# A change to a kernel

A Trainium2 kernel in raw Bass. Each change is traced through the code before it is run; then its result is given, and at the end why.

## The inputs

From the reference program:

~~~python
kernel_name = 'mk_xattn_ffn_d1_seqx_r8_c3f5f6'
~~~

The reference program's inputs, by name, type and shape:

~~~text
x: float32 [4, 512, 128]
ctx_1024: float32 [4, 77, 128]
mask_BxS2_bf0: bool [4, 77]
L0_xattn_Wq: float32 [128, 128]
L0_xattn_bq: float32 [128]
L0_xattn_Wk: float32 [128, 128]
L0_xattn_bk: float32 [128]
L0_xattn_Wv: float32 [128, 128]
L0_xattn_bv: float32 [128]
L0_xattn_Wo: float32 [128, 128]
L0_xattn_bo: float32 [128]
L0_ffn_w_r1: float32 [128, 32]
L0_ffn_b_r1: float32 [32]
L0_ffn_w_r2: float32 [32, 8]
L0_ffn_b_r2: float32 [8]
L0_ffn_w_h1: float32 [128, 32]
L0_ffn_b_h1: float32 [32]
L0_ffn_w_h2: float32 [32, 1]
L0_ffn_b_h2: float32 [1]
L0_ffn_expert_w1: float32 [8, 256, 64]
L0_ffn_expert_b1: float32 [8, 64]
L0_ffn_expert_w2: float32 [8, 64, 384]
L0_ffn_expert_b2: float32 [8, 384]
L0_ffn_w_s1: float32 [256, 64]
L0_ffn_b_s1: float32 [64]
L0_ffn_w_s2: float32 [64, 384]
L0_ffn_b_s2: float32 [384]
L0_ffn_shared_weight: float32 []
L0_ffn_w_f1: float32 [128, 256]
L0_ffn_b_f1: float32 [256]
L0_ffn_w_f2: float32 [256, 128]
L0_ffn_b_f2: float32 [128]
L0_ffn_integration_weight: float32 [128]
L0_ffn_mu: float32 [128]
~~~

## The kernel

This version passes the check below. Parts that the changes do not touch are left out, as marked.

~~~python
from contextlib import ExitStack
import numpy as np
import concourse.bass as bass
from concourse import mybir
F32 = mybir.dt.float32
F32R = mybir.dt.float32r
BF16 = mybir.dt.bfloat16
U32 = mybir.dt.uint32
U8 = mybir.dt.uint8
ACT = mybir.ActivationFunctionType
ALU = mybir.AluOpType
AX_X = mybir.AxisListType.X
P = 128
B, S, D = 4, 512, 128
KL = 77
NH, DH = 16, 8
NG = 4
NS = 4
ROWS = 32
ONE_ROW = 3 * DH
NT = S // P
E, H = 8, 64
NK = E * H // P
NB = B
NEG = -float(2 ** 100)
EPS = 1e-5
DT = 0.1
SOFTPLUS_CAP = 40.0
EXP_LN, GELU_TANH = 6, 10
G_BANKS = 3
MASK_ROUNDED = (3, 5, 7, 8)
POOL_CLEARS = 8
C_IDENT, C_EXPERT, C_ONEHOT, C_LO_Q, C_LO_K, C_SPLIT1, C_SPLIT2, C_END = 0, 128, 132, 133, 134, 135, 136, 137
V_B1, V_BS1, V_BF1, V_BF2, V_MU, V_IW, V_BH1, V_BR1, V_BS2, V_END = 0, 4, 5, 7, 8, 9, 10, 11, 12, 16
# ... lines 35 to 41 left out
    part = p % ROWS // DH
# ... lines 43 to 47 left out
PLACES = {
# ... lines 49 to 58 left out
SETUP = {"selmax": ((None, None, -16.5, None), 0), "clear": ((None, None, -60, None), 0), "vecs": ((1.4, 1.8, None, None), 0), "prep": ((None, None, -37, None), 0), "cols": ((-36, -35, None, None), 0), "ctxT": ((-35.9, -34.9, None, None), 0),
         "kproj": ((-35, -32, -31.9, None), 0.01), "vproj": ((-16.4, None, -16.3, None), 0), "setup2": ((None, 2.5, 2.5, None), 0), "w2split": ((None, None, None, 0), 0), "w1split": ((None, None, None, 6), 0)}
FIRST_FFN = {("halves", 0, 0): (None, 63.5, None, 64), ("round", 0, 0): (None, None, 73.6, None), ("low", 0, 0): (None, None, None, 74), ("low", 0, 2): (None, None, None, 75), ("w1", 0, 0): (64.6, 65.2, None, None), ("mask", 0, 0): (None, None, 73.5, None),
             ("mask", 0, 1): (None, None, 79, None), ("w2", 0, 0): (76, None, None, None)}
STEP = 24
FFN_PLACES = {
# ... lines 65 to 75 left out
TAIL = (("h1", "f1a", "f1b"), ("h2", "f2"))
ENGINES = ("pe", "act", "dve", "pool")
STAGE_COUNT = {"q": NG, "S": NG * NT, "sc": NH, "exp": NH, "pv": NH, "bc": 4, "kproj": NG}
def engine_order(engine):
    e = ENGINES.index(engine)
    placed = []
    for table, batches in ((PLACES, B), (SETUP, 1)):
        for stage, (at, pitch) in table.items():
            if at[e] is not None:
                placed += [(at[e] + NH * b + pitch * k, (stage, b, k)) for b in range(batches) for k in range(STAGE_COUNT.get(stage, 1))]
    placed += [(at[e], key) for key, at in FIRST_FFN.items() if at[e] is not None]
    placed.sort(key=lambda item: item[0])
    order = [key for at, key in placed]
    placed = [(STEP * s + at[e], (stage, s, k)) for (stage, k), at in FFN_PLACES.items() if at[e] is not None for s in range(2 * NB)]
    placed = [(at, key) for at, key in placed if key not in order and (key[0] != "fin" or key[1] >= NB)]
    placed.sort(key=lambda item: item[0])
    return order + [key for at, key in placed]
def act_steps(stage, i, k):
    if stage in ("gt", "halves"):
        return 1 if i < NB else 2
    return {"ln1r": 2, "cols": 3, "vecs": 2, "clear": 0, "ctxT": 1, "kproj": 1, "setup2": 1, "xT": 1, "q": 1, "mT": 1, "exp": 1, "ev": 1, "o2r": 2,
            "x2T": 1, "r1": 1, "lge": 1, "bc": 1, "w1": NK + 1, "tail": 3 - k, "sp": 2}.get(stage, 0)
def dve_steps(stage, i, k):
    if stage == "mix":
        return (4, 3, 8)[k] if i < NB else (5, 4, 10)[k]
    if stage == "bc":
        return k % 2
    return {"ln1": 9, "ln1x": 8, "clear": 14, "prep": 10, "selmax": 1, "kproj": NS, "vproj": NG, "setup2": 11, "q": 1, "S": 1, "ev": 1, "norm": 2,
            "o": 10, "o2x": 8, "lg": 11, "lgx": 4, "round": 1, "mask": 2 * NK, "cap": 1, "tail": 2, "fin": 1}.get(stage, 0)
def pool_steps(stage, i, k):
    if stage == "halves":
        return 1 if i < NB else 2
    return {"xbo": 1, "w1split": 2, "lgx": 4, "w2split": 2, "low": NK if k < 2 else 1, "add": 2}.get(stage, 0)
def max_read(s, k):
    return 6 if (s, k) == (2 * NB - 1, 2) else 1
class Done:
    def __init__(self, order, steps, total=0):
        self.before, self.steps = {}, steps
        for stage in order:
            self.before[stage] = total
            total += steps(*stage)
    def __call__(self, stage, b, k=0, i=None):
        return self.before[(stage, b, k)] + (self.steps(stage, b, k) if i is None else i)
def bank_jobs(order):
    jobs, used, turn = {}, [0] * G_BANKS, 0
    for stage, b, k in order:
        if stage == "w1":
            keys = [("w1", b, j) for j in range(NK + 1)]
        elif stage == "tail":
            keys = [(j, b) for j in TAIL[k]]
        elif stage in ("cols", "vecs", "ctxT", "kproj", "vproj", "xT", "q", "mT", "S", "o", "x2T", "r1", "lg", "bc", "fin"):
# ... lines 127 to 135 left out
def xattn_moe_kernel(nc, x, ctx, mask, Wq, bq, Wk, bk, Wv, bv, Wo, bo, w_r1, b_r1, w_r2, b_r2, w_h1, b_h1,
# ... lines 137 to 140 left out
    act_at, dve_at = Done(order["act"], act_steps), Done(order["dve"], dve_steps)
    pool_at = Done(order["pool"], pool_steps, POOL_CLEARS + 1)
    with ExitStack() as stack:
        def sb(name, shape, dt=F32):
            return stack.enter_context(nc.sbuf_tensor(name, shape, dt))
        def sem(name):
            return stack.enter_context(nc.semaphore(name))
        cst = sb("cst", [P, C_END])
        ident = cst[:, C_IDENT:C_IDENT + P]
# ... lines 150 to 152 left out
        x_tok = sb("x_tok", [P, B, NT, D])
# ... lines 154 to 161 left out
        KB = sb("KB", [P, B, NG, NS, KL], F32R)
        VB = sb("VB", [P, B, NS, NG, ROWS])
        OB = sb("OB", [P, NG, ROWS])
        ctx_tok = sb("ctx_tok", [P, B, D])
        ctxT = sb("ctxT", [P, B * KL])
# ... lines 167 to 172 left out
        qk_cols = sb("qk_cols", [P, 2, NG])
# ... lines 174 to 180 left out
        mT = sb("mT", [P, 2, S], F32R)
        PT = sb("PT", [P, 3, S])
# ... lines 183 to 196 left out
        cols = sb("cols", [P, V_END])
        half = sb("half", [P, 6])
# ... lines 199 to 206 left out
        wf1_sb = sb("wf1_sb", [P, 2 * D])
        wf2_sb = sb("wf2_sb", [P, 2, D])
        wh1_sb = sb("wh1_sb", [P, P])
        wh2_col = sb("wh2_col", [P, 1])
        wh2_sb = sb("wh2_sb", [P, P])
        xT = sb("xT", [P, NB, S])
        Wb = sb("Wb", [P, 2, NB, S])
        Ib = sb("Ib", [P, 2, NB, S], BF16)
        OH = sb("OH", [P, 2, NB, S], BF16)
# ... lines 216 to 222 left out
        mask_hi = qs[:].rearrange("p u g s -> p (u g) s")
# ... lines 224 to 227 left out
        st_b, st_g = [flat[0][:, 0, :], xnT[:, 1, :]], [flat[1][:, u, :] for u in range(2)]
        st_a = [t[:].rearrange("p g j r -> p (g j r)") for t in (WqA, WkA)]
        acc_g, acc_a = oT[:, 0, :], xnT[:, 0, :]
        nerr, tmp = ctx_tok[:].rearrange("p b d -> p (b d)"), W_att[:].rearrange("p w d -> p (w d)")
        x_hi, x_lo = (sel_max[:].rearrange("p h k -> p (h k)")[:, i * S:(i + 1) * S] for i in range(2))
        v_hi, v_lo = taken[:, 1, :], mT[:, 0, :]
        xnext, hh = oT[:, 1, :], flat[0][:, 1, :]
        fh = diag_w[:].rearrange("p u t d -> p u (t d)")
        th, rf, zf = rden, PT[:, 0, :], PT[:, 1, :]
        bank = [stack.enter_context(nc.psum_tensor(f"bank{i}", [P, 512], F32)) for i in range(8)]
        G = bank[0:3]
        ST = bank[3:6]
        NUM, DEN = bank[6], bank[7]
        CT = [[bank[3], bank[4], bank[5]], [bank[6], bank[7], bank[2]]]
# ... lines 242 to 244 left out
        out_done = sem("out_done")
        act_done, dve_done, pool_done = sem("act_done"), sem("dve_done"), sem("pool_done")
# ... lines 247 to 249 left out
        N_VEC, N_ATT, N_CTX, N_PROJ, N_FFN = 11, 5, 1, 5, 18
        def chunks(s):
            return 2 if s < NB else 3
        def chunk_order(s, k):
            return [0, 1, 2][:chunks(s)] if k < 2 or s == 2 * NB - 1 else [1, 2, 0] if s >= NB else [1, 0]
        def chunk_no(s, k, q):
            if k == 2 and q < chunks(s):
                q = chunk_order(s, k).index(q)
            return sum(3 * chunks(i) for i in range(s)) + k * chunks(s) + q
        def read_by(key):
            kind, b, *k = key
            if kind in ("cols", "vecs", "ctxT", "xT", "mT", "x2T", "r1", "bc"):
                return act_done, act_at(*key)
            if kind in ("kproj", "vproj", "q", "S", "fin"):
                return dve_done, dve_at(*key)
            if kind in ("o", "lg"):
                return dve_done, dve_at(kind, b, 0, 1)
            if kind == "w1":
                return act_done, act_at("w1", b, 0, k[0] + 1)
            part = int(kind in TAIL[1])
            return act_done, act_at("tail", b, part, TAIL[part].index(kind) + 1)
        before = {}
# ... lines 272 to 275 left out
        splits = [("kproj", 0, g) for g in range(NG)] + [("q", b, g) for b in range(B) for g in range(NG)]
        def await_product(eng, key):
            i, n = jobs[key]
            eng.wait_ge(bank_full[i], n + 1)
            return G[i]
        @block.sync
        def _(sp):
            def load(dst, src, signal):
                with nc.allow_non_contiguous_dma(reason="small parameters"):
                    sp.dma_start(dst, src).then_inc(signal, 16)
            def row(v):
                return v.rearrange("(a n) -> a n", a=1)
            load(x_tok[:, 0], x[0].rearrange("(t p) d -> p t d", p=P), x_in[0])
            load(cst[:], consts, const_in)
            load(ctx_tok[0:KL], ctx.rearrange("b k d -> k b d"), ctx_in)
            load(Wk_sb, Wk, attw_in)
            load(Wq_sb, Wq, attw_in)
            load(qk_rows[0:NG], bq.rearrange("(j g d) -> g j d", j=NS, g=NG), attw_in)
            load(qk_rows[NG:2 * NG], bk.rearrange("(j g d) -> g j d", j=NS, g=NG), attw_in)
            load(mask_words[:], row(mask), attw_in)
            load(Wv_sb, Wv, proj_in)
            load(bv_row[:], bv.partition_broadcast(KL), proj_in)
            load(Wo_sb, Wo, proj_in)
            load(bo_row[:], bo.partition_broadcast(P), proj_in)
            load(br2_row[:], b_r2.partition_broadcast(P), proj_in)
            load(x_tok[:, 1], x[1].rearrange("(t p) d -> p t d", p=P), x_in[1])
            sp.wait_ge(pool_done, 4)
            load(vec_rows[V_B1:V_B1 + 4, :], e_b1.rearrange("(k e) h -> k (e h)", e=2), vec_in)
            load(vec_rows[V_BS1:V_BS1 + 1, 0:H], row(b_s1), vec_in)
            load(vec_rows[V_BS1:V_BS1 + 1, H:P], row(b_s1), vec_in)
            load(vec_rows[V_BF1:V_BF1 + 2, :], b_f1.rearrange("(a n) -> a n", a=2), vec_in)
            load(vec_rows[V_BF2:V_BF2 + 1, :], row(b_f2), vec_in)
            load(vec_rows[V_MU:V_MU + 1, :], row(mu), vec_in)
            load(vec_rows[V_IW:V_IW + 1, :], row(iw), vec_in)
            load(vec_rows[V_BH1:V_BH1 + 1, 0:D // 4], row(b_h1), vec_in)
            load(vec_rows[V_BR1:V_BR1 + 1, 0:D // 4], row(b_r1), vec_in)
            load(vec_rows[V_BS2:V_BS2 + 3, :], b_s2.rearrange("(a n) -> a n", a=3), vec_in)
            load(shw[:, 0:1], shared_weight.partition_broadcast(P), vec_in)
            for b in range(2, B):
                load(x_tok[:, b], x[b].rearrange("(t p) d -> p t d", p=P), x_in[b])
            load(w_r1_sb[:], w_r1, ffnw_in)
            load(w_r2_sb[:], w_r2, ffnw_in)
            for f in range(2):
                load(w1_in[:, f, 0:NK].rearrange("c j (e h) -> c (j e) h", e=2), e_w1.rearrange("e (f c) h -> f c e h", f=2)[f], ffnw_in)
                for r in range(2):
                    load(w1_in[:, f, NK, r * H:(r + 1) * H], w_s1.rearrange("(f c) h -> f c h", f=2)[f], ffnw_in)
            load(w2_in[:, 0:NK], e_w2.rearrange("(k e) h o -> (e h) k o", e=2), ffnw_in)
            load(w2_in[0:H, NK], w_s2, ffnw_in)
            for r in range(3):
                load(b2_rep[r * E:(r + 1) * E], e_b2, ffnw_in)
            load(wf1_sb[:], w_f1, ffnw_in)
            load(wf2_sb[:], w_f2.rearrange("(a c) n -> c a n", a=2), ffnw_in)
            load(wh1_sb[:, 0:D // 4], w_h1, ffnw_in)
            load(wh2_col[0:D // 4], w_h2, ffnw_in)
            load(bh2[:], b_h2.partition_broadcast(P), ffnw_in)
            for b in range(B):
                sp.wait_ge(dve_done, dve_at("fin", NB + b))
                sp.dma_start(out[b].rearrange("(t p) d -> p t d", p=P), x_tok[:, b]).then_inc(out_done, 16)
            sp.wait_ge(out_done, 16 * B)
        @block.gpsimd
        def _(pool):
            n = [0]
            def step(ins):
                ins.then_inc(pool_done, 1)
                n[0] += 1
                if n[0] > 1:
                    pool.wait_ge(pool_done, n[0] - 1)
            def clears():
                tiles = [vec_rows[:], w2_in[:, NK], wh1_sb[:], wh2_col[:], VB[:], m_tok[:], PT[:], b2_s[:]]
                assert len(tiles) == POOL_CLEARS
                for t in tiles:
                    step(pool.memset(t, 0.0))
                pool.wait_ge(const_in, 16)
                step(pool.tensor_copy(ident_bf[:], ident))
            clears()
            for stage, b, k in order["pool"]:
# ... lines 352 to 366 left out
                elif stage == "low" and k < 2:
# ... lines 368 to 371 left out
                    for j in range(NK):
                        pool.wait_ge(dve_done, dve_at("mask", b, k, MASK_ROUNDED[j]))
                        step(pool.tensor_tensor(mask_lo[:, k * NK + j, :], masked[:, j, :], mask_hi[:, k * NK + j, :].bitcast(F32), ALU.subtract))
                elif stage == "low":
                    pool.wait_ge(dve_done, dve_at("round", b))
                    if b > 0:
                        pool.wait_ge(stream_full, chunk_no(b - 1, 1, 0))
                    step(pool.tensor_tensor(shared_lo, hid[:, NK, :], shared_hi[:].bitcast(F32), ALU.subtract))
                elif stage == "add":
                    u = (3 * b + k) % 2
                    pool.wait_ge(dve_done, dve_at("mix", b, k))
                    step(pool.tensor_tensor(acc_a, acc_a, st_b[u] if b < NB else st_a[u], ALU.add))
                    step(pool.tensor_tensor(acc_g, acc_g, st_g[u] if b < NB else st_b[u], ALU.add))
                elif stage == "xbo":
                    pool.wait_ge(proj_in, 16 * N_PROJ)
                    pool.wait_ge(dve_done, dve_at("ln1x", b))
                    step(pool.tensor_tensor(x_tok[:, b], x_tok[:, b], bo_row[:].unsqueeze(1).to_broadcast([P, NT, D]), ALU.add))
                elif stage == "lgx":
                    pool.wait_ge(dve_done, dve_at("lgx", b))
                    if b > 0:
                        pool.wait_ge(act_done, act_at("bc", b - 1, 3))
                    eye = ident.unsqueeze(1).to_broadcast([P, NT, P])
                    for slot in range(2):
# ... lines 395 to 399 left out
        def _(pe):
            def open_bank(key):
                if key in before:
                    pe.wait_ge(*read_by(before[key]))
                return G[jobs[key][0]]
            def full(key, last):
                last.then_inc(bank_full[jobs[key][0]], 1)
            def ffn_stage(stage, s, k):
# ... lines 408 to 420 left out
                elif stage == "w2":
# ... lines 422 to 437 left out
                    for q in chunk_order(s, k):
# ... lines 439 to 448 left out
                        if k > 0 and q == chunk_order(s, k)[0]:
                            pe.wait_ge(pool_done, pool_at("low", s, k - 1))
                        for j, hi, lo in units:
                            last = pe.matmul(t[:], lhsT=w2_hi[:, j, o:o + D], rhs=lo, start=False, stop=(j == units[-1][0]))
                        last.then_inc(stream_full, 1)
                elif stage == "tail" and k == 0:
                    pe.wait_ge(dve_done, dve_at("mix", s, 2))
                    t = open_bank(("h1", s))
                    full(("h1", s), pe.matmul(t[:], lhsT=wh1_sb[:], rhs=xnext, start=True, stop=True))
                    for a, name in enumerate(("f1a", "f1b")):
                        t = open_bank((name, s))
                        full((name, s), pe.matmul(t[:], lhsT=wf1_sb[:, a * D:(a + 1) * D], rhs=xnext, start=True, stop=True))
                elif stage == "tail":
                    t = open_bank(("h2", s))
                    pe.wait_ge(act_done, act_at("tail", s, 0, 1))
                    full(("h2", s), pe.matmul(t[:], lhsT=wh2_sb[:], rhs=hh, start=True, stop=True))
                    t = open_bank(("f2", s))
                    for a in range(2):
                        pe.wait_ge(act_done, act_at("tail", s, 0, 2 + a))
                        last = pe.matmul(t[:], lhsT=wf2_sb[:, a, :], rhs=fh[:, a, :], start=(a == 0), stop=(a == 1))
                    full(("f2", s), last)
                elif stage == "fin":
                    t = open_bank((stage, s, 0))
                    pe.wait_ge(dve_done, dve_at("tail", s, 1))
                    for i in range(NT):
                        last = pe.transpose(t[:, i * P:(i + 1) * P], zf[:, i * P:(i + 1) * P], ident)
                    full((stage, s, 0), last)
            for stage, b, k in order["pe"]:
                if (stage, b, k) in jobs and stage in PLACES | SETUP:
                    t = open_bank((stage, b, k))
                if stage == "cols":
                    pe.wait_ge(dve_done, dve_at("prep", 0))
                    pe.wait_ge(const_in, 16)
                    full((stage, b, k), pe.transpose(t[:, 0:2 * NG], qk_arr[:].rearrange("p j r -> p (j r)"), ident[0:2 * NG, 0:2 * NG]))
# ... lines 483 to 501 left out
                elif stage == "xT":
                    pe.wait_ge(dve_done, dve_at("ln1x", b))
                    for i in range(NT):
                        last = pe.transpose(t[:, i * P:(i + 1) * P], xn[:, 0, i, :], ident)
                    full((stage, b, k), last)
                elif stage == "q":
                    pe.wait_ge(act_done, act_at("xT", b))
                    full((stage, b, k), pe.matmul(t[:], lhsT=WqA[:, k], rhs=xnT[:, b % 2, :], start=True, stop=True))
                elif stage == "S":
                    g, i = k // NT, k % NT
                    if b == 0 and k == 0:
                        pe.wait_ge(dve_done, dve_at("kproj", 0, NG - 1))
                    if i == 0:
                        pe.wait_ge(dve_done, dve_at("q", b, g))
# ... lines 516 to 574 left out
        def _(act):
            n = [0]
            def step(ins):
                ins.then_inc(act_done, 1)
                n[0] += 1
                if n[0] > 1:
                    act.wait_ge(act_done, n[0] - 1)
            def settle():
                act.wait_ge(act_done, n[0])
            def rstd(r):
                step(act.activation(rs[:, r, 0, :], rs[:, r, 3, :], ACT.Ln))
                settle()
                step(act.activation(rs[:, r, 1, :], rs[:, r, 0, :], ACT.Exp, scale=-0.5))
            loaded = [None]
            def functions(chosen):
                if loaded[0] != chosen:
                    act.add_instruction(mybir.InstLoadActFuncSet(name=nc.get_next_instruction_name(), act_func_set_id=chosen, ins=[], outs=[]))
                    loaded[0] = chosen
# ... lines 593 to 595 left out
            for stage, b, k in order["act"]:
# ... lines 597 to 617 left out
                elif stage in ("kproj", "q"):
                    t = await_product(act, (stage, b, k))
                    use = splits.index((stage, b, k))
                    if use >= 2:
# ... lines 622 to 626 left out
                elif stage == "xT":
                    t = await_product(act, (stage, b, k))
                    if b >= 2:
                        await_product(act, ("q", b - 2, NG - 1))
                    step(act.activation(xnT[:, b % 2, :], t[:], ACT.Copy))
                elif stage == "ev":
                    act.wait_ge(pv_done, NH * (b + 1))
                    if b >= 2:
                        await_product(act, ("o", b - 2, 0))
                    step(act.activation(oT[:, b % 2, :], NUM[:], ACT.Copy))
                elif stage == "mT":
                    t = await_product(act, (stage, b, k))
                    if b >= 2:
                        act.wait_ge(scores_full, NH * (b - 1))
# ... lines 641 to 678 left out
                elif stage == "w1":
                    s = b
                    if s > 0:
                        act.wait_ge(dve_done, dve_at("mask", s - 1, 1))
                        act.wait_ge(pool_done, pool_at("low", s - 1, 2))
                    else:
                        act.wait_ge(pool_done, pool_at("w2split", 0))
                    for j in range(NK + 1):
                        t = await_product(act, (stage, s, j))
                        step(act.activation(hid[:, j, :], t[:], ACT.Gelu, bias=cols[:, V_B1 + j:V_B1 + j + 1]))
                elif stage == "tail" and k == 0:
                    s = b
                    if s > 0:
                        await_product(act, ("f2", s - 1))
                    t = await_product(act, ("h1", s))
                    step(act.activation(hh, t[:], ACT.Gelu, bias=cols[:, V_BH1:V_BH1 + 1]))
                    for a, name in enumerate(("f1a", "f1b")):
                        t = await_product(act, (name, s))
                        step(act.activation(fh[:, a, :], t[:], ACT.Gelu, bias=cols[:, V_BF1 + a:V_BF1 + a + 1]))
                elif stage == "tail":
                    s = b
                    if s > 0:
                        act.wait_ge(dve_done, dve_at("tail", s - 1, 1))
                    t = await_product(act, ("h2", s))
                    step(act.activation(th[:], t[:], ACT.Tanh, bias=half[:, 2:3], scale=0.5))
                    t = await_product(act, ("f2", s))
                    step(act.activation(rf, t[:], ACT.Identity, bias=cols[:, V_BF2:V_BF2 + 1]))
                elif stage == "gt":
                    s, u = b, (3 * b + k) % 2
                    if 3 * s + k >= 2:
                        act.wait_ge(dve_done, dve_at("mix", (3 * s + k - 2) // 3, (3 * s + k - 2) % 3))
                    if k == 0 and s > 0:
                        act.wait_ge(pool_done, pool_at("add", s - 1, 1))
                    act.wait_ge(stream_full, chunk_no(s, k, 1) + 1)
                    step(act.activation(st_g[u], CT[u][1][:], ACT.Tanh, scale=0.5, **({"bias": half[:, 1:2]} if k == 0 else {})))
# ... lines 714 to 716 left out
                elif stage == "sp":
                    u = (3 * b + k) % 2
                    act.wait_ge(dve_done, dve_at("cap", b, k))
                    step(act.activation(st_b[u], st_b[u], ACT.Exp))
                    settle()
                    step(act.activation(st_b[u], st_b[u], ACT.Ln, bias=1.0))
# ... lines 723 to 725 left out
        def _(dve):
            n = [0]
            def step(ins):
                ins.then_inc(dve_done, 1)
                n[0] += 1
                if n[0] > 1:
                    dve.wait_ge(dve_done, n[0] - 1)
            def settle():
                dve.wait_ge(dve_done, n[0])
            def row_stats(r, src):
                for t in range(NT):
                    step(dve.bn_stats(stats[:, r, t, :], src[:, t, :]))
                settle()
                for t in range(NT):
                    step(dve.bn_aggr(mv[:, r, t, :], stats[:, r, t, :]))
                settle()
                step(dve.tensor_scalar(rs[:, r, 3, :], mv[:, r, :, 1], EPS, None, ALU.add))
# ... lines 743 to 755 left out
            for stage, b, k in order["dve"]:
# ... lines 757 to 786 left out
                elif stage in ("kproj", "q"):
                    t = await_product(dve, (stage, b, k))
                    dve.wait_ge(act_done, act_at(stage, b, k))
                    high = taken[:, splits.index((stage, b, k)) % 2, :].bitcast(F32)
                    if stage == "q":
                        if b >= 2:
                            dve.wait_ge(scores_full, NH * (b - 2) + NS * (k + 1))
                        step(dve.scalar_tensor_tensor(qs[:, b % 2, k, :], t[:], qk_cols[:, 0, k:k + 1], high, ALU.add, ALU.subtract))
                    else:
                        for j in range(NS):
                            r = slice(ROWS * j, ROWS * (j + 1))
                            step(dve.scalar_tensor_tensor(
                                KB[r, :, k, j, :], t[r, 0:B * KL].rearrange("p (b k) -> p b k", b=B), qk_cols[r, 1, k:k + 1],
                                high[r, 0:B * KL].rearrange("p (b k) -> p b k", b=B), ALU.add, ALU.subtract))
                elif stage == "vproj":
                    t = await_product(dve, (stage, b, k))
                    dve.wait_ge(pool_done, POOL_CLEARS)
                    for g in range(NG):
                        step(dve.tensor_tensor(
# ... lines 806 to 896 left out
                    def rounded(j):
                        step(dve.tensor_copy(mask_hi[:, k * NK + j, :], masked[:, j, :]))
# ... lines 899 to 906 left out
                elif stage == "cap":
                    u = (3 * b + k) % 2
                    dve.wait_ge(stream_full, chunk_no(b, k, 0) + 1)
                    if k == 0:
                        if b > 0:
                            dve.wait_ge(pool_done, pool_at("add", b - 1, 1))
                        step(dve.tensor_scalar(st_b[u], CT[u][0][:], cols[:, V_BS2 + 1:V_BS2 + 2], SOFTPLUS_CAP, ALU.add, ALU.min))
                    else:
                        step(dve.tensor_scalar(st_b[u], CT[u][0][:], SOFTPLUS_CAP, None, ALU.min))
                elif stage == "mix":
# ... lines 917 to 922 left out
                    if k == 0:
                        dve.wait_ge(act_done, act_at("sp", s, k))
                        step(dve.scalar_tensor_tensor(beta, CT[u][0][:], bias, beta, ALU.add, ALU.max))
                        step(dve.tensor_scalar(nerr, xT[:, c, :], -1.0, cols[:, V_MU:V_MU + 1], ALU.mult, ALU.add))
# ... lines 927 to 936 left out
                    elif not second:
# ... lines 938 to 944 left out
                        if k == 2:
                            dve.wait_ge(pool_done, pool_at("add", s, 1))
                            step(dve.tensor_tensor(acc_a, acc_a, beta, ALU.add))
                            step(dve.tensor_tensor(acc_g, acc_g, gate, ALU.add))
# ... lines 949 to 952 left out
                    else:
                        def softplus():
                            dve.wait_ge(act_done, act_at("sp", s, k))
                            step(dve.tensor_tensor(beta, CT[u][0][:], beta, ALU.max))
# ... lines 957 to 962 left out
                        if k == 2:
                            dve.wait_ge(pool_done, pool_at("add", s, 1))
                            settle()
                            step(dve.tensor_tensor(acc_a, acc_a, alpha, ALU.add))
# ... lines 967 to 972 left out
                        settle()
                        step(dve.tensor_tensor(beta, gate, beta, ALU.mult))
                        if k == 2:
                            settle()
                            step(dve.tensor_tensor(acc_g, acc_g, beta, ALU.add))
                            settle()
                            step(dve.scalar_tensor_tensor(acc_g, acc_g, DT / 2, nerr, ALU.mult, ALU.mult))
                            settle()
                            step(dve.tensor_tensor(xnext, acc_g, acc_a, ALU.add))
                elif stage == "tail":
                    s, c = b, b % NB
                    dve.wait_ge(act_done, act_at("tail", s, 1))
                    settle()
                    step(dve.scalar_tensor_tensor(tmp, th[:], 1.0, rf, ALU.add, ALU.mult))
                    settle()
                    step(dve.scalar_tensor_tensor(xT[:, c, :] if s < NB else zf, tmp, half[:, 3:4], xT[:, c, :], ALU.mult, ALU.add))
                elif stage == "fin":
                    c = b % NB
                    t = await_product(dve, (stage, b, k))
                    step(dve.tensor_tensor(x_tok[:, c].rearrange("p t d -> p (t d)"), t[:], x_tok[:, c].rearrange("p t d -> p (t d)"), ALU.add))
                if (stage, b, k) in dve_at.before:
                    assert n[0] == dve_at(stage, b, k), (stage, b, k, n[0], dve_at(stage, b, k))
INPUTS = ["x", "ctx_1024", "mask_BxS2_bf0", "L0_xattn_Wq", "L0_xattn_bq", "L0_xattn_Wk", "L0_xattn_bk", "L0_xattn_Wv",
# ... lines 996 to 1000 left out
def kernel(**inputs):
# ... lines 1002 to 1005 left out
    for name in INPUTS + ["shape_constants"]:
# ... lines 1007 to 1012 left out
        args.append(nc.dram_tensor(f"in_{name}_dram", a.shape, mybir.dt.from_np(a.dtype), kind="ExternalInput").ap())
    args.append(nc.dram_tensor("out_0_dram", (B, S, D), F32, kind="ExternalOutput").ap())
# ... lines 1015 to 1018 left out
~~~

## The check

Each version is built for the chip and then run in the instruction-level simulator with its race detector on. The run must end, and the outputs must be finite and agree with the reference within bounds. A version can fail by a data race, a semaphore race, a deadlock, NaN or inf, wrong values, a read of memory that it has not written, or a refusal by the build. The simulator fills memory that was never written with NaN and refuses most reads of bytes that still belong to an earlier tile.

## Change 1, to the kernel above

~~~diff
--- before.py
+++ after.py
@@ -57,7 +57,7 @@
     "lge": ((None, 28.6, None, None), 0), "lgx": ((None, None, 29.6, 30), 0), "bc": ((32, 32.6, 33, None), 1),
 }
 SETUP = {"selmax": ((None, None, -16.5, None), 0), "clear": ((None, None, -60, None), 0), "vecs": ((1.4, 1.8, None, None), 0), "prep": ((None, None, -37, None), 0), "cols": ((-36, -35, None, None), 0), "ctxT": ((-35.9, -34.9, None, None), 0),
-         "kproj": ((-35, -32, -31.9, None), 0.01), "vproj": ((-16.4, None, -16.3, None), 0), "setup2": ((None, 2.5, 2.5, None), 0), "w2split": ((None, None, None, 0), 0), "w1split": ((None, None, None, 6), 0)}
+         "kput": ((None, -31.7, None, None), 0.01), "kproj": ((-35, -32, -31.9, None), 0.01), "vproj": ((-16.4, None, -16.3, None), 0), "setup2": ((None, 2.5, 2.5, None), 0), "w2split": ((None, None, None, 0), 0), "w1split": ((None, None, None, 6), 0)}
 FIRST_FFN = {("halves", 0, 0): (None, 63.5, None, 64), ("round", 0, 0): (None, None, 73.6, None), ("low", 0, 0): (None, None, None, 74), ("low", 0, 2): (None, None, None, 75), ("w1", 0, 0): (64.6, 65.2, None, None), ("mask", 0, 0): (None, None, 73.5, None),
              ("mask", 0, 1): (None, None, 79, None), ("w2", 0, 0): (76, None, None, None)}
 STEP = 24
@@ -75,7 +75,7 @@
 }
 TAIL = (("h1", "f1a", "f1b"), ("h2", "f2"))
 ENGINES = ("pe", "act", "dve", "pool")
-STAGE_COUNT = {"q": NG, "S": NG * NT, "sc": NH, "exp": NH, "pv": NH, "bc": 4, "kproj": NG}
+STAGE_COUNT = {"q": NG, "S": NG * NT, "sc": NH, "exp": NH, "pv": NH, "bc": 4, "kproj": NG, "kput": NG}
 def engine_order(engine):
     e = ENGINES.index(engine)
     placed = []
@@ -91,23 +91,33 @@
     placed.sort(key=lambda item: item[0])
     return order + [key for at, key in placed]
 def act_steps(stage, i, k):
+    if (stage, k) == ("sp", 2):
+        return 2 * len(parts(i))
+    if stage == "tail":
+        return len(TAIL[k]) * len(parts(i))
     if stage in ("gt", "halves"):
         return 1 if i < NB else 2
-    return {"ln1r": 2, "cols": 3, "vecs": 2, "clear": 0, "ctxT": 1, "kproj": 1, "setup2": 1, "xT": 1, "q": 1, "mT": 1, "exp": 1, "ev": 1, "o2r": 2,
-            "x2T": 1, "r1": 1, "lge": 1, "bc": 1, "w1": NK + 1, "tail": 3 - k, "sp": 2}.get(stage, 0)
+    return {"ln1r": 2, "cols": 3, "vecs": 2, "ctxT": 1, "kput": 2, "kproj": 1, "setup2": 1, "xT": 1, "q": 1, "mT": 1, "exp": 1, "ev": 1, "o2r": 2,
+            "x2T": 1, "r1": 1, "lge": 1, "bc": 1, "w1": NK + 1, "sp": 2}.get(stage, 0)
 def dve_steps(stage, i, k):
     if stage == "mix":
-        return (4, 3, 8)[k] if i < NB else (5, 4, 10)[k]
+        return (4, 3, 8)[k] if i < NB else (5, 4, 5 + 5 * len(parts(i)))[k]
+    if (stage, k) == ("cap", 2) or stage == "fin":
+        return len(parts(i))
+    if stage == "tail":
+        return 2 * len(parts(i))
     if stage == "bc":
         return k % 2
-    return {"ln1": 9, "ln1x": 8, "clear": 14, "prep": 10, "selmax": 1, "kproj": NS, "vproj": NG, "setup2": 11, "q": 1, "S": 1, "ev": 1, "norm": 2,
-            "o": 10, "o2x": 8, "lg": 11, "lgx": 4, "round": 1, "mask": 2 * NK, "cap": 1, "tail": 2, "fin": 1}.get(stage, 0)
+    return {"ln1": 9, "ln1x": 8, "clear": 14, "prep": 10, "selmax": 1, "kproj": 3, "vproj": NG, "setup2": 11, "q": 1, "S": 1, "ev": 1, "norm": 2,
+            "o": 10, "o2x": 8, "lg": 11, "lgx": 4, "round": 1, "mask": 2 * NK, "cap": 1}.get(stage, 0)
 def pool_steps(stage, i, k):
     if stage == "halves":
         return 1 if i < NB else 2
     return {"xbo": 1, "w1split": 2, "lgx": 4, "w2split": 2, "low": NK if k < 2 else 1, "add": 2}.get(stage, 0)
 def max_read(s, k):
     return 6 if (s, k) == (2 * NB - 1, 2) else 1
+def parts(s):
+    return [slice(0, S)] if s < 2 * NB - 1 else [slice(0, S // 2), slice(S // 2, S)]
 class Done:
     def __init__(self, order, steps, total=0):
         self.before, self.steps = {}, steps
@@ -122,8 +132,10 @@
         if stage == "w1":
             keys = [("w1", b, j) for j in range(NK + 1)]
         elif stage == "tail":
-            keys = [(j, b) for j in TAIL[k]]
-        elif stage in ("cols", "vecs", "ctxT", "kproj", "vproj", "xT", "q", "mT", "S", "o", "x2T", "r1", "lg", "bc", "fin"):
+            keys = [(j, b, h) for h in range(len(parts(b))) for j in TAIL[k]]
+        elif stage == "fin":
+            keys = [("fin", b, h) for h in range(len(parts(b)))]
+        elif stage in ("cols", "vecs", "ctxT", "kproj", "vproj", "xT", "q", "mT", "S", "o", "x2T", "r1", "lg", "bc"):
             keys = [(stage, b, k)]
         else:
             keys = []
@@ -220,6 +232,7 @@
         w1_in = staged[:, 0:2 * (NK + 1) * P].rearrange("p (f j n) -> p f j n", f=2, j=NK + 1)
         b2_rep = staged[0:3 * E, 3 * S:3 * S + 3 * D]
         shared_hi = sb("shared_hi", [P, S], F32R)
+        keys_split = Wb[:].rearrange("p u b s -> p (u b s)")[:, 0:2 * B * KL].rearrange("p (i b k) -> p i b k", i=2, b=B)
         mask_hi = qs[:].rearrange("p u g s -> p (u g) s")
         mask_lo = KB[:].rearrange("p b g j k -> p (b g j k)")[:, 0:2 * NK * S].rearrange("p (u s) -> p u s", s=S)
         shared_lo = taken[:, 0, :]
@@ -260,14 +273,16 @@
             kind, b, *k = key
             if kind in ("cols", "vecs", "ctxT", "xT", "mT", "x2T", "r1", "bc"):
                 return act_done, act_at(*key)
-            if kind in ("kproj", "vproj", "q", "S", "fin"):
+            if kind in ("kproj", "vproj", "q", "S"):
                 return dve_done, dve_at(*key)
+            if kind == "fin":
+                return dve_done, dve_at("fin", b, 0, k[0] + 1)
             if kind in ("o", "lg"):
                 return dve_done, dve_at(kind, b, 0, 1)
             if kind == "w1":
                 return act_done, act_at("w1", b, 0, k[0] + 1)
             part = int(kind in TAIL[1])
-            return act_done, act_at("tail", b, part, TAIL[part].index(kind) + 1)
+            return act_done, act_at("tail", b, part, k[0] * len(TAIL[part]) + TAIL[part].index(kind) + 1)
         before = {}
         for key, (i, n) in jobs.items():
             if n:
@@ -329,9 +344,12 @@
             load(wh2_col[0:D // 4], w_h2, ffnw_in)
             load(bh2[:], b_h2.partition_broadcast(P), ffnw_in)
             for b in range(B):
-                sp.wait_ge(dve_done, dve_at("fin", NB + b))
-                sp.dma_start(out[b].rearrange("(t p) d -> p t d", p=P), x_tok[:, b]).then_inc(out_done, 16)
-            sp.wait_ge(out_done, 16 * B)
+                cut = parts(NB + b)
+                for h, part in enumerate(cut):
+                    sp.wait_ge(dve_done, dve_at("fin", NB + b, 0, h + 1))
+                    tiles = slice(part.start // P, part.stop // P)
+                    sp.dma_start(out[b].rearrange("(t p) d -> p t d", p=P)[:, tiles], x_tok[:, b, tiles]).then_inc(out_done, 16)
+            sp.wait_ge(out_done, 16 * sum(len(parts(NB + b)) for b in range(B)))
         @block.gpsimd
         def _(pool):
             n = [0]
@@ -452,27 +470,28 @@
                             last = pe.matmul(t[:], lhsT=w2_hi[:, j, o:o + D], rhs=lo, start=False, stop=(j == units[-1][0]))
                         last.then_inc(stream_full, 1)
                 elif stage == "tail" and k == 0:
-                    pe.wait_ge(dve_done, dve_at("mix", s, 2))
-                    t = open_bank(("h1", s))
-                    full(("h1", s), pe.matmul(t[:], lhsT=wh1_sb[:], rhs=xnext, start=True, stop=True))
-                    for a, name in enumerate(("f1a", "f1b")):
-                        t = open_bank((name, s))
-                        full((name, s), pe.matmul(t[:], lhsT=wf1_sb[:, a * D:(a + 1) * D], rhs=xnext, start=True, stop=True))
+                    for h, part in enumerate(parts(s)):
+                        pe.wait_ge(dve_done, dve_at("mix", s, 2) - len(parts(s)) + h + 1)
+                        for name, lhsT in (("h1", wh1_sb[:]), ("f1a", wf1_sb[:, 0:D]), ("f1b", wf1_sb[:, D:2 * D])):
+                            t = open_bank((name, s, h))
+                            full((name, s, h), pe.matmul(t[:, part], lhsT=lhsT, rhs=xnext[:, part], start=True, stop=True))
                 elif stage == "tail":
-                    t = open_bank(("h2", s))
-                    pe.wait_ge(act_done, act_at("tail", s, 0, 1))
-                    full(("h2", s), pe.matmul(t[:], lhsT=wh2_sb[:], rhs=hh, start=True, stop=True))
-                    t = open_bank(("f2", s))
-                    for a in range(2):
-                        pe.wait_ge(act_done, act_at("tail", s, 0, 2 + a))
-                        last = pe.matmul(t[:], lhsT=wf2_sb[:, a, :], rhs=fh[:, a, :], start=(a == 0), stop=(a == 1))
-                    full(("f2", s), last)
+                    for h, part in enumerate(parts(s)):
+                        t = open_bank(("h2", s, h))
+                        pe.wait_ge(act_done, act_at("tail", s, 0, 3 * h + 1))
+                        full(("h2", s, h), pe.matmul(t[:, part], lhsT=wh2_sb[:], rhs=hh[:, part], start=True, stop=True))
+                        t = open_bank(("f2", s, h))
+                        for a in range(2):
+                            pe.wait_ge(act_done, act_at("tail", s, 0, 3 * h + 2 + a))
+                            last = pe.matmul(t[:, part], lhsT=wf2_sb[:, a, :], rhs=fh[:, a, part], start=(a == 0), stop=(a == 1))
+                        full(("f2", s, h), last)
                 elif stage == "fin":
-                    t = open_bank((stage, s, 0))
-                    pe.wait_ge(dve_done, dve_at("tail", s, 1))
-                    for i in range(NT):
-                        last = pe.transpose(t[:, i * P:(i + 1) * P], zf[:, i * P:(i + 1) * P], ident)
-                    full((stage, s, 0), last)
+                    for h, part in enumerate(parts(s)):
+                        t = open_bank((stage, s, h))
+                        pe.wait_ge(dve_done, dve_at("tail", s, 1, len(parts(s)) + h + 1))
+                        for i in range(part.start, part.stop, P):
+                            last = pe.transpose(t[:, i:i + P], zf[:, i:i + P], ident)
+                        full((stage, s, h), last)
             for stage, b, k in order["pe"]:
                 if (stage, b, k) in jobs and stage in PLACES | SETUP:
                     t = open_bank((stage, b, k))
@@ -511,6 +530,7 @@
                     g, i = k // NT, k % NT
                     if b == 0 and k == 0:
                         pe.wait_ge(dve_done, dve_at("kproj", 0, NG - 1))
+                        pe.wait_ge(act_done, act_at("kput", 0, NG - 1))
                     if i == 0:
                         pe.wait_ge(dve_done, dve_at("q", b, g))
                     full((stage, b, k), pe.matmul(t[:, 0:NS * KL], lhsT=qs[:, b % 2, g, i * P:(i + 1) * P],
@@ -624,6 +644,11 @@
                     c, width = (C_LO_Q, C_LO_K)[w], (S, B * KL)[w]
                     step(act.activation(taken[:, use % 2, 0:width], t[:, 0:width], ACT.Identity,
                                         bias=qk_taken[:, w, k:k + 1], scale=cst[:, c:c + 1]))
+                elif stage == "kput":
+                    act.wait_ge(dve_done, dve_at("kproj", 0, k, 1))
+                    for j in (0, 1):
+                        r = slice(ROWS * j, ROWS * (j + 1))
+                        step(act.activation(KB[r, :, k, j, :], keys_split[r, k % 2], ACT.Copy))
                 elif stage == "xT":
                     t = await_product(act, (stage, b, k))
                     if b >= 2:
@@ -689,20 +714,22 @@
                 elif stage == "tail" and k == 0:
                     s = b
                     if s > 0:
-                        await_product(act, ("f2", s - 1))
-                    t = await_product(act, ("h1", s))
-                    step(act.activation(hh, t[:], ACT.Gelu, bias=cols[:, V_BH1:V_BH1 + 1]))
-                    for a, name in enumerate(("f1a", "f1b")):
-                        t = await_product(act, (name, s))
-                        step(act.activation(fh[:, a, :], t[:], ACT.Gelu, bias=cols[:, V_BF1 + a:V_BF1 + a + 1]))
+                        await_product(act, ("f2", s - 1, 0))
+                    for h, part in enumerate(parts(s)):
+                        t = await_product(act, ("h1", s, h))
+                        step(act.activation(hh[:, part], t[:, part], ACT.Gelu, bias=cols[:, V_BH1:V_BH1 + 1]))
+                        for a, name in enumerate(("f1a", "f1b")):
+                            t = await_product(act, (name, s, h))
+                            step(act.activation(fh[:, a, part], t[:, part], ACT.Gelu, bias=cols[:, V_BF1 + a:V_BF1 + a + 1]))
                 elif stage == "tail":
                     s = b
                     if s > 0:
                         act.wait_ge(dve_done, dve_at("tail", s - 1, 1))
-                    t = await_product(act, ("h2", s))
-                    step(act.activation(th[:], t[:], ACT.Tanh, bias=half[:, 2:3], scale=0.5))
-                    t = await_product(act, ("f2", s))
-                    step(act.activation(rf, t[:], ACT.Identity, bias=cols[:, V_BF2:V_BF2 + 1]))
+                    for h, part in enumerate(parts(s)):
+                        t = await_product(act, ("h2", s, h))
+                        step(act.activation(th[:, part], t[:, part], ACT.Tanh, bias=half[:, 2:3], scale=0.5))
+                        t = await_product(act, ("f2", s, h))
+                        step(act.activation(rf[:, part], t[:, part], ACT.Identity, bias=cols[:, V_BF2:V_BF2 + 1]))
                 elif stage == "gt":
                     s, u = b, (3 * b + k) % 2
                     if 3 * s + k >= 2:
@@ -716,10 +743,13 @@
                         step(act.activation(st_a[u], CT[u][2][:], ACT.Tanh, scale=0.5, **({"bias": half[:, 0:1]} if k == 0 else {})))
                 elif stage == "sp":
                     u = (3 * b + k) % 2
-                    act.wait_ge(dve_done, dve_at("cap", b, k))
-                    step(act.activation(st_b[u], st_b[u], ACT.Exp))
-                    settle()
-                    step(act.activation(st_b[u], st_b[u], ACT.Ln, bias=1.0))
+                    cut = parts(b if k == 2 else 0)
+                    for h, part in enumerate(cut):
+                        act.wait_ge(dve_done, dve_at("cap", b, k) - len(cut) + h + 1)
+                        step(act.activation(st_b[u][:, part], st_b[u][:, part], ACT.Exp))
+                    for part in cut:
+                        settle()
+                        step(act.activation(st_b[u][:, part], st_b[u][:, part], ACT.Ln, bias=1.0))
                 if (stage, b, k) in act_at.before:
                     assert n[0] == act_at(stage, b, k), (stage, b, k, n[0], act_at(stage, b, k))
         @block.vector
@@ -793,11 +823,15 @@
                             dve.wait_ge(scores_full, NH * (b - 2) + NS * (k + 1))
                         step(dve.scalar_tensor_tensor(qs[:, b % 2, k, :], t[:], qk_cols[:, 0, k:k + 1], high, ALU.add, ALU.subtract))
                     else:
-                        for j in range(NS):
+                        if k >= 2:
+                            dve.wait_ge(act_done, act_at("kput", 0, k - 2))
+                        step(dve.scalar_tensor_tensor(
+                            keys_split[:, k % 2], t[:, 0:B * KL].rearrange("p (b k) -> p b k", b=B), qk_cols[:, 1, k:k + 1],
+                            high[:, 0:B * KL].rearrange("p (b k) -> p b k", b=B), ALU.add, ALU.subtract))
+                        settle()
+                        for j in (2, 3):
                             r = slice(ROWS * j, ROWS * (j + 1))
-                            step(dve.scalar_tensor_tensor(
-                                KB[r, :, k, j, :], t[r, 0:B * KL].rearrange("p (b k) -> p b k", b=B), qk_cols[r, 1, k:k + 1],
-                                high[r, 0:B * KL].rearrange("p (b k) -> p b k", b=B), ALU.add, ALU.subtract))
+                            step(dve.tensor_copy(KB[r, :, k, j, :], keys_split[r, k % 2]))
                 elif stage == "vproj":
                     t = await_product(dve, (stage, b, k))
                     dve.wait_ge(pool_done, POOL_CLEARS)
@@ -912,7 +946,8 @@
                             dve.wait_ge(pool_done, pool_at("add", b - 1, 1))
                         step(dve.tensor_scalar(st_b[u], CT[u][0][:], cols[:, V_BS2 + 1:V_BS2 + 2], SOFTPLUS_CAP, ALU.add, ALU.min))
                     else:
-                        step(dve.tensor_scalar(st_b[u], CT[u][0][:], SOFTPLUS_CAP, None, ALU.min))
+                        for part in parts(b if k == 2 else 0):
+                            step(dve.tensor_scalar(st_b[u][:, part], CT[u][0][:, part], SOFTPLUS_CAP, None, ALU.min))
                 elif stage == "mix":
                     s, c, i = b, b % NB, 3 * b + k
                     u, second = i % 2, b >= NB
@@ -951,9 +986,11 @@
                             settle()
                             step(dve.tensor_tensor(xnext, acc_g, xT[:, c, :], ALU.add))
                     else:
+                        cut = parts(s if k == 2 else 0)
                         def softplus():
-                            dve.wait_ge(act_done, act_at("sp", s, k))
-                            step(dve.tensor_tensor(beta, CT[u][0][:], beta, ALU.max))
+                            for h, part in enumerate(cut):
+                                dve.wait_ge(act_done, act_at("sp", s, k) - len(cut) + h + 1)
+                                step(dve.tensor_tensor(beta[:, part], CT[u][0][:, part], beta[:, part], ALU.max))
                         if max_read(s, k) == 1:
                             softplus()
                         dve.wait_ge(act_done, act_at("gt", s, k))
@@ -970,26 +1007,34 @@
                             step(dve.tensor_tensor(acc_a, acc_a, xT[:, c, :], ALU.add))
                         if max_read(s, k) > 1:
                             softplus()
-                        settle()
-                        step(dve.tensor_tensor(beta, gate, beta, ALU.mult))
+                        def each(op, out, in0, in1, scalar=None):
+                            for part in cut:
+                                if len(cut) == 1:
+                                    settle()
+                                if scalar is None:
+                                    step(dve.tensor_tensor(out[:, part], in0[:, part], in1[:, part], op))
+                                else:
+                                    step(dve.scalar_tensor_tensor(out[:, part], in0[:, part], scalar, in1[:, part], op, ALU.mult))
+                        each(ALU.mult, beta, gate, beta)
                         if k == 2:
-                            settle()
-                            step(dve.tensor_tensor(acc_g, acc_g, beta, ALU.add))
-                            settle()
-                            step(dve.scalar_tensor_tensor(acc_g, acc_g, DT / 2, nerr, ALU.mult, ALU.mult))
-                            settle()
-                            step(dve.tensor_tensor(xnext, acc_g, acc_a, ALU.add))
+                            each(ALU.add, acc_g, acc_g, beta)
+                            each(ALU.mult, acc_g, acc_g, nerr, DT / 2)
+                            each(ALU.add, xnext, acc_g, acc_a)
                 elif stage == "tail":
                     s, c = b, b % NB
-                    dve.wait_ge(act_done, act_at("tail", s, 1))
-                    settle()
-                    step(dve.scalar_tensor_tensor(tmp, th[:], 1.0, rf, ALU.add, ALU.mult))
-                    settle()
-                    step(dve.scalar_tensor_tensor(xT[:, c, :] if s < NB else zf, tmp, half[:, 3:4], xT[:, c, :], ALU.mult, ALU.add))
+                    settle()
+                    for h, part in enumerate(parts(s)):
+                        dve.wait_ge(act_done, act_at("tail", s, 1, 2 * h + 2))
+                        step(dve.scalar_tensor_tensor(tmp[:, part], th[:, part], 1.0, rf[:, part], ALU.add, ALU.mult))
+                    for part in parts(s):
+                        settle()
+                        to = xT[:, c, part] if s < NB else zf[:, part]
+                        step(dve.scalar_tensor_tensor(to, tmp[:, part], half[:, 3:4], xT[:, c, part], ALU.mult, ALU.add))
                 elif stage == "fin":
-                    c = b % NB
-                    t = await_product(dve, (stage, b, k))
-                    step(dve.tensor_tensor(x_tok[:, c].rearrange("p t d -> p (t d)"), t[:], x_tok[:, c].rearrange("p t d -> p (t d)"), ALU.add))
+                    rows = x_tok[:, b % NB].rearrange("p t d -> p (t d)")
+                    for h, part in enumerate(parts(b)):
+                        t = await_product(dve, (stage, b, h))
+                        step(dve.tensor_tensor(rows[:, part], t[:, part], rows[:, part], ALU.add))
                 if (stage, b, k) in dve_at.before:
                     assert n[0] == dve_at(stage, b, k), (stage, b, k, n[0], dve_at(stage, b, k))
 INPUTS = ["x", "ctx_1024", "mask_BxS2_bf0", "L0_xattn_Wq", "L0_xattn_bq", "L0_xattn_Wk", "L0_xattn_bk", "L0_xattn_Wv",
~~~

### Trace

1. The hunks, in order.
- SETUP and STAGE_COUNT: new ACT stage `kput`, four trips at -31.7 + 0.01k.
- `act_steps`, `dve_steps`, `parts`: new counts. `parts(7)` is two halves, 0:256 and 256:512; every other step has one part.
- `bank_jobs`: tail and fin keys carry h.
- `keys_split`: a view of `Wb`, 2*4*77 = 616 fp32 columns.
- `read_by`: offsets for fin and tail.
- SP: the output of batch 3 goes in two DMAs.
- PE tail and fin are halved, and stage S gains a wait on `kput`.
- ACT: `kput` is added; tail and sp are halved.
- DVE: `kproj` becomes one add plus two copies; cap, softplus, mix, tail and fin are halved.

2. Counts.
- ACT `clear` leaves the dict, and `.get` returns 0, as before.
- ACT tail: `len(TAIL[k])` is 3 and 2, equal to `3 - k`; step 7 has 6 and 4. The loops issue 3 per h and 2 per h.
- sp (7,2): two Exp and two Ln make 4.
- cap (7,2) has 2 steps.
- DVE tail 7: two tmp writes and two results make 4.
- mix (7,2): the old 10 was 5 others, softplus and four tail operations. The new count is 5 + 2 + 4*2 = 15 = 5 + 5*2. For s = 4..6 it is 10.
- `kproj`: 1 + 2 = 3, and `kput`: 2. The assertions agree.

3. Key projection, by trips. ACT issues kproj 0..3 (-32..-31.97), then kput 0..3 (-31.7..). DVE kproj 0 and 1 need no `kput`. DVE kproj 2 waits `act_at("kput", 0, 0)`, which stands behind ACT kproj 3. Can that be a cycle? The `use >= 2` wait in ACT is partly left out; with a slot depth of two, ACT kproj 3 needs DVE kproj 1 at most, and that has no `kput` dependency. kput 0 then needs only the first DVE step of kproj 0. DVE kproj 3 needs kput 1, which needs DVE kproj 1. The chain moves forward. An ACT q trip placed before kput 0 would be dangerous, but the place of q is unprinted.

4. Slots of `keys_split`. DVE writes slot 0 at k=0 and again at k=2. The ACT readers of k=0 are covered by the kput 0 wait. The DVE readers are kproj 0's copies, steps 2 and 3 of the group, while k=2's write is step 7; `step` waits for n-1 after each issue, so both are complete. Within one trip, `settle()` stands between the add and the copies, as a same-engine read after write needs; the Trainium skill says the Vector drain does not make one safe. ACT reads only after `dve_at("kproj", 0, k, 1)`.

5. Operands. `keys_split[r, k % 2]` is [32, 4, 77], and `KB[r, :, k, j, :]` has the same shape. ACT covers partitions 0 and 32, DVE 64 and 96: disjoint, and all 128 rows are written. The value is fp32 until the one conversion to F32R. Copy needs no particular activation table, since every set carries it. Stage S waits DVE kproj 3 and ACT kput 3 before the first read of `KB`, so both writers are ordered.

6. Does anything else hold `Wb` then? Its printed declaration is a separate tile of 2*4*512 = 4096 columns, so 616 fit, and every read cell was first written by the DVE add. Its ordinary users are unprinted; by its name it receives the bc weights, placed at 32. Whether `staged` or `w2_in`, loaded by SP early, views `Wb` is in left-out lines. The printed offset `3 * S : 3 * S + 3 * D` ends at 1920, which would fit several tiles, so no fault can be drawn from it.

7. Softplus chain at (7,2). cap writes half 0, then half 1. ACT waits `dve_at("cap") - 2 + h + 1`: total-1, then total. Both Exp run, then Ln on each half with `settle()`. DVE waits `act_at("sp") - 2 + h + 1`: Ln 0, then Ln 1. With one part each formula reduces to the full count, and `parts(... if k == 2 else 0)` keeps k = 0 and 1 whole.

8. Does `each` without `settle()` leave a hazard? Number mix (7,2): softplus 6, 7; mult 8, 9; add 10, 11; stt 12, 13; xnext 14, 15. Before 8 is issued, the wait after 7 requires 6. Before 10, the wait after 9 requires 8. Before 12, 10 is complete; before 14, 12 is; before 15, 13 is. Every dependency among these ten steps lies exactly two back. The earlier acc_a operations end by step 5, long before 14. With one part, `len(cut) == 1` keeps each settle. `max_read` still says 6 while the second maximum is step 7. Would a stream reuse bank 6 too soon? (7,2) is the last chunk group, and the G banks are 0, 1 and 2, so no later stream writes bank 6.

9. PE tail 0 at s=7. It waits mix total-1 (xnext half 0, step 14), then total (step 15). DVE may write columns 256:512 of `xnext` while PE reads 0:256: disjoint bytes. All reads of `CT`, bank 2 included, precede step 14. Six jobs follow in key order h1, f1a, f1b per h, matching the PE loop. `read_by` for ("f1a", 7, 1) gives 1*3 + 1 + 1 = 5, ACT's fifth step. PE opens ("h1", 7, 1) only after a former reader, which needs only earlier products, so nothing waits in a circle. The slot choice in `bank_jobs` is partly left out, but its keys match the issue order.

10. PE tail 1: waits 3h+1, 3h+2, 3h+3 match ACT's Gelu steps for hh, fh[0] and fh[1]. ACT writes half 1 of `hh` beside PE's read of half 0, again disjoint. `read_by` for ("f2", 7, 1) is 1*2 + 1 + 1 = 4. ACT's `("f2", s - 1, 0)` always names a one-part step, since s-1 is at most 6.

11. DVE tail waits `2 * h + 2`: th and rf of that half. The results are steps 3 and 4, each behind `settle()`. PE fin waits `len(parts(s)) + h + 1` = 3, 4; for one part it is 2. Transposes use i = 0, 128, then 256, 384, and DVE adds exactly those columns.

12. Output: batch 3 waits fin step 1 and sends tiles 0:2, then step 2 and tiles 2:4. DVE's second add touches only tiles 2:4. The final wait is 16*5 = 80, matching five DMAs; no intermediate value of `out_done` is waited on.

13. Weighing: counts, keys and waits close on the printed lines. The riskiest new access is the borrowed `Wb` area; its internal reuse is closed by `act_at("kput", 0, k - 2)`, while its outside aliases stay unprinted. The missing settles in `each` are closed by the n-1 wait in `step`. The forecast is a pass.

Verdict before the run: it passes the check (chance of passing: 82 in 100).

### Result

The version passed the check.

## Why change 1 passed

A near version failed with a data race:

~~~text
RaceCondition: Serialization hazard (Pool instruction with Q7 core 4 reading SBUF partitions 64-79 then Pool instruction with Q7 core 0 reading SBUF partitions 64-79): the earlier instruction is Pool instruction #15 and engine Pool is only synchronized with Pool instructions through #13 when the current instruction issues; two Q7 cores both reading, or both writing, the same 16 SBUF partitions at the same time can corrupt data and hang the Pool engine (seen on trn2 hardware). Make the Pool engine wait for the earlier instruction's completion before it issues the current one.
Earlier instruction:
[cut]
~~~

From that version to this one (the hunks that bear on the fault; 2 others are left out):

~~~diff
--- before.py
+++ after.py
@@ -58,5 +58,5 @@
 }
 SETUP = {"selmax": ((None, None, -16.5, None), 0), "clear": ((None, None, -60, None), 0), "vecs": ((1.4, 1.8, None, None), 0), "prep": ((None, None, -37, None), 0), "cols": ((-36, -35, None, None), 0), "ctxT": ((-35.9, -34.9, None, None), 0),
-         "kput": ((None, -31.7, None, -31.5), 0.01), "kproj": ((-35, -32, -31.9, None), 0.01), "vproj": ((-16.4, None, -16.3, None), 0), "setup2": ((None, 2.5, 2.5, None), 0), "w2split": ((None, None, None, 0), 0), "w1split": ((None, None, None, 6), 0)}
+         "kput": ((None, -31.7, None, None), 0.01), "kproj": ((-35, -32, -31.9, None), 0.01), "vproj": ((-16.4, None, -16.3, None), 0), "setup2": ((None, 2.5, 2.5, None), 0), "w2split": ((None, None, None, 0), 0), "w1split": ((None, None, None, 6), 0)}
 FIRST_FFN = {("halves", 0, 0): (None, 63.5, None, 64), ("round", 0, 0): (None, None, 73.6, None), ("low", 0, 0): (None, None, None, 74), ("low", 0, 2): (None, None, None, 75), ("w1", 0, 0): (64.6, 65.2, None, None), ("mask", 0, 0): (None, None, 73.5, None),
              ("mask", 0, 1): (None, None, 79, None), ("w2", 0, 0): (76, None, None, None)}
@@ -401,8 +401,4 @@
                     step(pool.tensor_tensor(acc_a, acc_a, st_b[u] if b < NB else st_a[u], ALU.add))
                     step(pool.tensor_tensor(acc_g, acc_g, st_g[u] if b < NB else st_b[u], ALU.add))
-                elif stage == "kput":
-                    pool.wait_ge(dve_done, dve_at("kproj", 0, k, 1))
-                    r = slice(ROWS * 2, ROWS * 3)
-                    step(pool.tensor_copy(KB[r, :, k, 2, :], keys_split[r, k % 2]))
                 elif stage == "xbo":
                     pool.wait_ge(proj_in, 16 * N_PROJ)
@@ -831,11 +826,11 @@
                         if k >= 2:
                             dve.wait_ge(act_done, act_at("kput", 0, k - 2))
-                            dve.wait_ge(pool_done, pool_at("kput", 0, k - 2))
                         step(dve.scalar_tensor_tensor(
                             keys_split[:, k % 2], t[:, 0:B * KL].rearrange("p (b k) -> p b k", b=B), qk_cols[:, 1, k:k + 1],
                             high[:, 0:B * KL].rearrange("p (b k) -> p b k", b=B), ALU.add, ALU.subtract))
                         settle()
-                        r = slice(ROWS * 3, ROWS * 4)
-                        step(dve.tensor_copy(KB[r, :, k, 3, :], keys_split[r, k % 2]))
+                        for j in (2, 3):
+                            r = slice(ROWS * j, ROWS * (j + 1))
+                            step(dve.tensor_copy(KB[r, :, k, j, :], keys_split[r, k % 2]))
                 elif stage == "vproj":
                     t = await_product(dve, (stage, b, k))
~~~

The easiest place to break was the new move of `keys_split` into `KB` in four 32-row quarters. This version shares it between two engines: ACT's `kput` copies `for j in (0, 1)`, and DVE, after `settle()`, copies `for j in (2, 3)`. `"kput": ((None, -31.7, None, None), 0.01)` leaves Pool without a place.

The near version gave Pool the quarter `slice(ROWS * 2, ROWS * 3)`, partitions 64 to 95. The message states the rule: two Q7 cores must not read the same 16 partitions at once. Cores are counted from the operand's start partition, so core 0 reads 64-79 in that copy and core 4 in one that starts at 0. The pair is likely Pool's `xbo` add of batch 0, which starts at partition 0, and the first `kput` copy.

Pool's `step` waits only for `n[0] - 1` after each issue, so the newest instruction may still run when the next starts. The near branch waited on `dve_done`, which here did not show the earlier Pool instruction complete. Here DVE does that quarter. Reuse of a slot is held by `dve.wait_ge(act_done, act_at("kput", 0, k - 2))`, and PE's first read of `KB` by the waits on DVE `kproj` and ACT `kput`.

On a chip. No chip run of this version is shown, and a pass in the simulator leaves that open.

The trace in hindsight. The forecast was right. Steps 3 to 5 decided it for the key split, and step 8 for the halved tail. The recount agrees: `kproj` 3 steps, `kput` 2, mix (7,2) 5 + 5 * 2 = 15 with each dependency among the last ten two back, the third `keys_split` write as step 7, and 16 * 5 = 80 for `out_done`. Step 6 rested on left-out lines about other users of `Wb`, step 3 on the unprinted place of ACT's q and the partly hidden `use >= 2` wait, and step 9 on the slot choice in `bank_jobs`; the pass settles these for the simulator. The trace did not consider a Pool share of the copies, which this version does not have.

To carry over. When per-quarter copies are divided among engines, check any Pool copy that starts above partition 0 against every Pool instruction that may still run beside it. Count Q7 cores from each operand's start, and look for a wait on that instruction's completion before the new one issues.
